# A change to a kernel

A Trainium2 kernel in Tile for eight cores. Each change is traced through the code before it is run; then its result is given, and at the end why.

## The inputs

From the reference program:

~~~python
kernel_name = 'mk_adaln_d2_jaxref_r8_f7acf5'
~~~

The reference program's inputs, by name, type and shape, before any split over the cores:

~~~text
L0_attn_x: bfloat16 [2, 1024, 256]
L0_attn_Wq: bfloat16 [256, 256]
L0_attn_bq: bfloat16 [256]
L0_attn_Wk: bfloat16 [256, 256]
L0_attn_bk: bfloat16 [256]
L0_attn_Wv: bfloat16 [256, 256]
L0_attn_bv: bfloat16 [256]
L0_ffn_gate_w: bfloat16 [64, 256]
L0_ffn_gu_w: bfloat16 [64, 128, 256]
L0_ffn_dp_w: bfloat16 [64, 256, 64]
L0_ffn_sh_gate_w: bfloat16 [64, 256]
L0_ffn_sh_up_w: bfloat16 [64, 256]
L0_ffn_sh_down_w: bfloat16 [256, 64]
L0_ffn_sh_gate1_w: bfloat16 [1, 256]
L0_c: bfloat16 [2, 256]
L0_wmod: bfloat16 [256, 1536]
L1_attn_W_query: bfloat16 [256, 256]
L1_attn_W_key: bfloat16 [256, 256]
L1_attn_W_value: bfloat16 [256, 256]
L1_attn_W_out: bfloat16 [256, 256]
L1_attn_b_out: bfloat16 [256]
L1_ffn_W_q: bfloat16 [256, 128]
L1_ffn_keys: bfloat16 [2, 64, 64]
L1_ffn_down_embed: bfloat16 [512, 256]
L1_ffn_up_embed: bfloat16 [512, 256]
L1_ffn_gate_w: bfloat16 [256, 1024]
L1_ffn_up_w: bfloat16 [256, 1024]
L1_ffn_down_w: bfloat16 [1024, 256]
L1_c: bfloat16 [2, 256]
L1_wmod: bfloat16 [256, 1536]
~~~

## The kernel

This version passes the check below. Parts that the changes do not touch are left out, as marked.

~~~python
import numpy as np
import ml_dtypes
from concourse import mybir
import concourse.bass as bass
F32 = mybir.dt.float32
BF = mybir.dt.bfloat16
FH = mybir.dt.float16
AF = mybir.ActivationFunctionType
ALU = mybir.AluOpType
AX = mybir.AxisListType
ALL = ("core_a", "core_b", "hbm")
GROUPS = [list(range(8))]
def input_shard_spec():
    return {
        "L0_attn_x": (None, ALL, None),
        "L0_ffn_gu_w": (ALL, None, None),
        "L0_ffn_dp_w": (ALL, None, None),
    }
def _token_of_slot():
    m = np.arange(128)
    return 2 * (m % 64) + m // 64
def kernel(tc, ins, outs):
    nc = tc.nc
    out = outs[0]
# ... lines 25 to 46 stand in the diff
        nc.scalar.dma_start(out=xo[64:128], in_=xv[1])
        rows = sb.tile([8, 256], BF, name="rows")
        V.memset(rows[:], 0.0)
        identh = sb.tile([128, 128], FH, name="identh")
# ... lines 51 to 106 stand in the diff
        G.memset(mw[:, 0:896], 0.0)
        G.memset(mw[:, 1024:1920], -1e30)
        V.tensor_copy(mw[:, 896:1024], dneg)
        mask0 = sb.tile([128, 1024], BF, name="mask0")
        V.tensor_copy(mask0[:], mw[:, bass.ds((7 - pid) * 128, 1024)])
        ones1 = sb.tile([1, 128], BF, name="ones1")
        V.memset(ones1[:], 1.0)
# ... lines 114 to 117 left out
        colsp = small(BF)
        for t in range(2):
            PE.transpose(colsp[:, 8 * t:8 * t + 8], rows[0:8, 128 * t:128 * t + 128], ident[0:8, 0:8])
        cols = sb.tile([128, 2, 8], F32, name="cols")
        V.tensor_copy(cols[:].rearrange("p t c -> p (t c)"), colsp[:, 0:16])
        ct = sb.tile([128, 2, 4], F32, name="ct")
        S.activation(ct[:], cols[:, :, 0:4], AF.Tanh, scale=0.5)
        sc = sb.tile([128, 2, 4], F32, name="sc")
        V.scalar_tensor_tensor(out=sc[:], in0=ct[:], scalar=1.0, in1=cols[:, :, 0:4], op0=ALU.add, op1=ALU.mult)
        sch = sb.tile([128, 2, 4], FH, name="sch")
        V.tensor_scalar(out=sch[:], in0=sc[:], scalar1=0.5, scalar2=None, op0=ALU.mult)
        scb = sb.tile([128, 2, 4, 128], FH, name="scb")
        V.tensor_copy(scb[:], sch[:].unsqueeze(3).to_broadcast([128, 2, 4, 128]))
# ... lines 131 to 137 stand in the diff
                for kt in range(2):
                    PE.matmul(p[:, 2 * blk:2 * blk + 2], wmod[L][:, kt, 128 * blk:128 * blk + 128],
# ... lines 140 to 161 stand in the diff
                V.scalar_tensor_tensor(out=t[:, gi].rearrange("p b f -> p (b f)"), in0=s[:], scalar=-1.0, in1=a[:],
                                       op0=ALU.add, op1=ALU.mult)
        def layernorm(x_ap, name):
            st = wk.tile([128, 6], F32, name="lnst")
            V.bn_stats(out=st[:], in_=x_ap)
            mv = wk.tile([128, 2], F32, name="lnmv")
            V.bn_aggr(out=mv[:], in_=st[:])
            ve = wk.tile([128, 1], F32, name="lnve")
            V.tensor_scalar(out=ve[:], in0=mv[:, 1:2], scalar1=1e-5, scalar2=None, op0=ALU.add)
            rs = wk.tile([128, 1], F32, name="lnrs")
            G.tensor_tensor(out=rs[:], in0=ve[:], in1=mhalf[:, 0:1], op=ALU.pow)
            n = wk.tile([128, 256], FH, name="lnn")
            V.tensor_scalar(out=n[:], in0=x_ap, scalar1=mv[:, 0:1], scalar2=rs[:], op0=ALU.subtract, op1=ALU.mult)
            return n
        def normT(n, L, which, b, name, natural=False):
            p = small(FH)
            for kt in range(2):
                PE.transpose(p[:, 128 * kt:128 * kt + 128], n[:, 128 * kt:128 * kt + 128], identh[:])
            hT = wk.tile([128, 2, 128], FH, name=name)
            so, co = (0, 2) if which == 0 else (6, 8)
            for kt in range(2):
                o = hT[:, kt, :]
                i = p[:, 128 * kt:128 * kt + 128]
                if natural:
                    o = o.rearrange("p (u t) -> p t u", t=2)
                    i = i.rearrange("p (t u) -> p t u", t=2)
                if kt == 0:
                    S.activation(o, i, AF.Identity, bias=modc[L][:, so + kt, b:b + 1], scale=modc[L][:, co + kt, b:b + 1])
                else:
                    V.tensor_scalar(out=o, in0=i, scalar1=modc[L][:, co + kt, b:b + 1],
                                    scalar2=modc[L][:, so + kt, b:b + 1], op0=ALU.mult, op1=ALU.add)
            return hT
        def bcast(dst, src, stream, **kw):
            with tc.collective(replica_groups=GROUPS, shared_outs=[dst], sems=1, stream=stream) as cc:
# ... lines 196 to 263 stand in the diff
        shT = sb.tile([128, 2, 128], BF, name="shT")
        shdT = sb.tile([64, 256], BF, name="shdT")
        Mk = sb.tile([128, 2, 2, 128], FH, name="Mk")
        deT = sb.tile([128, 2, 512], BF, name="deT")
        def prep_router():
            p = small(BF, 1024)
            for kt in range(2):
                PE.transpose(p[:, 64 * kt:64 * kt + 64], gwn[:, 128 * kt:128 * kt + 128], ident[0:64, 0:64])
            V.tensor_copy(gwT[:].rearrange("p a b -> p (a b)"), p[:, 0:128])
        def prep_experts():
            i = 0
            for kt in range(2):
                for q in range(2):
                    p = small(BF, 1024)
# ... lines 278 to 290 left out
            for t in range(2):
# ... lines 292 to 296 left out
                else:
                    S.copy(dT[:, :, :, t], p[:, 0:512].rearrange("p (j q) -> p j q", j=4))
            p = small(BF, 1024)
            for kt in range(2):
                PE.transpose(p[:, 128 * kt:128 * kt + 128], shn[:, 128 * kt:128 * kt + 128], ident)
                PE.transpose(p[0:64, 256 + 128 * kt:384 + 128 * kt], shdn[:, kt, :], ident)
# ... lines 303 to 305 left out
        def prep_l1():
            G.memset(wqk[:], 0.0)
            for kt in range(2):
                for i in range(2):
                    G.tensor_copy(wqk[:, kt, :, i, :, 0:16], wqkv[:, kt, i, :].rearrange("p (s h d) -> p s h d", s=8, h=2))
# ... lines 311 to 317 stand in the diff
                for t in range(2):
                    for h in range(2):
                        c0 = 128 * kt + 64 * t
                        PE.matmul(ph[h][:, c0:c0 + 64], wqT[64 * h:64 * h + 64, 128 * kt:128 * kt + 128],
                                  keys[64 * h:64 * h + 64, t, :], start=True, stop=True)
            for h in range(2):
                S.copy(Mk[:].rearrange("p a b c -> p (a b) c")[:, :, 64 * h:64 * h + 64], ph[h][:, 0:256].rearrange("p (a c) -> p a c", c=64))
            for kt in range(2):
                p = small(BF, 1024)
                for q in range(4):
                    PE.transpose(p[:, 128 * q:128 * q + 128], den[:, q, 128 * kt:128 * kt + 128], ident)
                S.copy(deT[:, kt, :], p[:, 0:512])
        Wb = [sb.tile([128, 4, 1024], FH, name=f"Wb{b}") for b in range(2)]
        shp = [sb.tile([64, 128], FH, name=f"shp{b}") for b in range(2)]
        hT2s = []
        def stage_b(b):
            n = layernorm(x1[b][:], "n2")
            hT = normT(n, 0, 1, b, "hTb")
            hT2s.append(hT)
            bcast(HT[b][:], hT[:].rearrange("p a c -> p (a c)"), f"s{b}", repeat="R p f -> S p R f")
            p = small()
            for kt in range(2):
                PE.matmul(p[:, 0:64], hT[:, kt, :], gwT[:, kt, :], start=(kt == 0), stop=(kt == 1))
            lg = wk.tile([128, 64], F32, name="lg")
            V.tensor_copy(lg[:], p[:, 0:64])
            m8 = wk.tile([128, 8], F32, name="m8")
            V.max(out=m8[:], in_=lg[:])
            nm = wk.tile([128, 1], F32, name="nmb")
            V.tensor_scalar(out=nm[:], in0=m8[:, 0:1], scalar1=-1.0, scalar2=None, op0=ALU.mult)
            e = wk.tile([128, 64], F32, name="eb")
            S.activation(e[:], lg[:], AF.Exp, bias=nm[:])
            w = wk.tile([128, 64], F32, name="wb_")
            ws = wk.tile([128, 1], F32, name="wsb")
            V.scalar_tensor_tensor(out=w[:], in0=lg[:], scalar=m8[:, 7:8], in1=e[:], op0=ALU.is_ge, op1=ALU.mult, accum_out=ws[:])
            rw = wk.tile([128, 1], F32, name="rwb")
            V.reciprocal(out=rw[:], in_=ws[:])
            wh = wk.tile([128, 64], FH, name="whb")
            V.tensor_scalar(out=wh[:], in0=w[:], scalar1=rw[:], scalar2=None, op0=ALU.mult)
            pw = small(FH)
            PE.transpose(pw[0:64, 0:128], wh[:], identh[:])
            wT = wk.tile([64, 128], FH, name="wTb")
            V.tensor_copy(wT[:], pw[0:64, 0:128])
            wdst = wd[b][:, :].rearrange("e (r f) -> e r f", r=8)
            bcast(wdst, wT[:], f"s{b}", rearrange="R (S e) f -> S e R f")
# ... lines 362 to 367 stand in the diff
                    lhs = g1b[:, kt, :] if i == 2 else shT[:, kt, 64 * i:64 * i + 64]
                    PE.matmul(p[0:64, 128 * i:128 * i + 128], lhs, hT[:, kt, :], start=(kt == 0), stop=(kt == 1))
# ... lines 370 to 382 stand in the diff
                for j in range(4):
                    gu = big()
                    for g in range(2):
# ... lines 386 to 396 stand in the diff
                        for j in range(4):
                            PE.matmul(dp[:, 256 * r2:256 * r2 + 256], inter[:, j, 128 * (rr + r2):128 * (rr + r2) + 128],
                                      dT[:, j].rearrange("p q t -> p (q t)"), start=(j == 0), stop=(j == 3))
                    r = 4 * c + rr
                    S.copy(part[b][:, r:r + 2, :].rearrange("p a b -> p (a b)"), dp[:])
            bcast(RB[b][:], part[b][:], f"s{b}", rearrange="R p S f -> S p R f")
        def stage_c2(b):
            p = small()
            PE.matmul(p[:, 0:256], shp[b][:], shdT[:], start=True, stop=False)
            for r in range(8):
                PE.matmul(p[:, 0:256], identh[:], RB[b][:, r, :], start=False, stop=(r == 7))
            t = wk.tile([128, 256], F32, name="t2", tag="tf")
            V.tensor_tensor(out=t[:], in0=p[:, 0:256], in1=modg[0][:, 1, b, :], op=ALU.mult)
            V.tensor_tensor(out=x2[b][:], in0=t[:], in1=x1[b][:], op=ALU.add)
        Qd = [sb.tile([64, 8, 128], FH, name=f"Qd{b}") for b in range(2)]
        Kd = [sb.tile([64, 8, 128], FH, name=f"Kd{b}") for b in range(2)]
        Vd = [sb.tile([128, 8, 34], FH, name=f"Vd{b}") for b in range(2)]
        vsrc = [sb.tile([128, 8, 2, 17], FH, name=f"vsrc{b}") for b in range(2)]
        for b in range(2):
            G.memset(vsrc[b][:], 1.0)
        Cd = [sb.tile([128, 8, 32], FH, name=f"Cd{b}") for b in range(2)]
        x3 = [sb.tile([128, 256], F32, name=f"x3{b}") for b in range(2)]
        def stage_d1(b):
            n = layernorm(x2[b][:], "n3")
            hT = normT(n, 1, 0, b, "hTd")
            qk = wk.tile([128, 8, 128], FH, name="qkd", tag="p16", bufs=6)
            p = big()
# ... lines 424 to 431 stand in the diff
            V.tensor_copy(vsrc[b][:, :, :, 0:16], pv[:, 0:256].rearrange("p (s h d) -> p s h d", s=8, h=2))
# ... lines 433 to 457 stand in the diff
            ctx = wk.tile([128, 8, 2, 16], FH, name="ctxd")
            V.tensor_tensor(out=ctx[:], in0=cv[:, :, :, 0:16], in1=rc[:].unsqueeze(3).to_broadcast([128, 8, 2, 16]), op=ALU.mult)
            bcast(Cd[b][:], ctx[:].rearrange("p q h d -> p q (h d)"), f"s{b}", rearrange="R p S f -> S p R f")
        def stage_d3(b):
            p = small(FH)
# ... lines 463 to 474 stand in the diff
        H4 = [HT[b][:].rearrange("p a c -> p (a c)").rearrange("p (k c) -> p k c", k=2) for b in range(2)]
        hT4s = []
        ysum = []
        def stage_e1(b):
            n = layernorm(x3[b][:], "n4")
            hT = normT(n, 1, 1, b, f"hTe{b}", natural=True)
            hT4s.append(hT)
            bcast(H4[b], hT[:], f"s{b}", repeat="R p k c -> S p k (R c)")
        def hperm(ap):
            return ap
        mid = [sb.tile([128, 8, 128], FH, name=f"mid{b}") for b in range(2)]
        sA = [sb.tile([128, 512], F32, name=f"sA{b}") for b in range(2)]
        def slots(hT, kt):
            return hT[:, kt, :].rearrange("p (u t) -> p t u", t=2)
# ... lines 489 to 508 stand in the diff
            for t in range(2):
                hsel = wk.tile([128, 2, 64], FH, name="hsel")
                V.tensor_copy(hsel[:], H4[t][:, :, bass.ds(512 * b + 64 * pid, 64)])
# ... lines 512 to 520 left out
            nm = wk.tile([128, 2], F32, name="nme")
            for t in range(2):
                V.max(out=t8[:, t, :], in_=rr[:, t, :])
            V.tensor_scalar(out=nm[:], in0=t8[:, :, 0], scalar1=-1.0, scalar2=None, op0=ALU.mult)
            for t in range(2):
                S.activation(ex[:, t, :], rr[:, t, :], AF.Exp, bias=nm[:, t:t + 1])
                S.activation(e8[:, t, :], t8[:, t, :], AF.Exp, bias=nm[:, t:t + 1])
            cmb = wk.tile([128, 8, 8], F32, name="cmbe")
            V.tensor_tensor(out=cmb[:], in0=e8[:, 0, :].unsqueeze(2).to_broadcast([128, 8, 8]),
                            in1=e8[:, 1, :].unsqueeze(1).to_broadcast([128, 8, 8]), op=ALU.mult)
            top = wk.tile([128, 8], F32, name="tope")
            V.max(out=top[:], in_=cmb[:].rearrange("p a b -> p (a b)"))
# ... lines 533 to 544 stand in the diff
            V.tensor_tensor(out=dz[:], in0=Z[:], in1=sw[:], op=ALU.subtract)
            V.tensor_tensor(out=W[:, 511:512], in0=W[:, 511:512], in1=dz[:], op=ALU.add)
            a = wk.tile([128, 512], FH, name="ae", tag="slc", bufs=3)
            V.scalar_tensor_tensor(out=a[:], in0=W[:], scalar=rz[:], in1=sA[b][:], op0=ALU.mult, op1=ALU.mult)
            pt = small(FH)
            for q in range(4):
                PE.transpose(pt[:, 128 * q:128 * q + 128], a[:, 128 * q:128 * q + 128], identh[:])
            aT = wk.tile([128, 4, 128], FH, name="aTe")
            S.copy(aT[:].rearrange("p a b -> p (a b)"), pt[:])
            y = small()
            for blk in range(8):
                PE.matmul(y[:, 0:256], mid[b][:, blk, :], dw1[:, blk, :], start=(blk == 0), stop=False)
            for q in range(4):
                PE.matmul(y[:, 0:256], aT[:, q, :], ue[:, q, :], start=False, stop=(q == 3))
            t = wk.tile([128, 256], F32, name="t4", tag="tf")
# ... lines 560 to 579 stand in the diff
        stage_c(0)
        stage_c2(0)
        stage_c(1)
# ... lines 583 to 595 left out
~~~

## The check

Each version is built for the chip and then run in the instruction-level simulator with its race detector on. The run must end, and the outputs must be finite and agree with the reference within bounds. A version can fail by a data race, a semaphore race, a deadlock, NaN or inf, wrong values, a read of memory that it has not written, or a refusal by the build. The simulator fills memory that was never written with NaN and refuses most reads of bytes that still belong to an earlier tile. Tile gives a tile its slot at its first write; tiles of one tag take their slots in the order in which the code first writes them, while other ready work may be reordered; a deadlock over slots is found when the kernel is built.

## Change 1, to the kernel above

~~~diff
--- before.py
+++ after.py
@@ -25,22 +25,39 @@
     V, S, G, PE = nc.vector, nc.scalar, nc.gpsimd, nc.tensor
     tok = _token_of_slot()
     diag_neg = np.where(tok[None, :] > tok[:, None], -1e30, 0.0).astype(ml_dtypes.bfloat16)
-    keep01 = (tok[None, :] >= tok[:, None]).astype(ml_dtypes.bfloat16)
+    diag_negT = np.ascontiguousarray(diag_neg.T)
     ident_np = np.eye(128).astype(ml_dtypes.bfloat16)
-    consts = np.concatenate([ident_np, diag_neg, keep01], axis=1)
+    consts = np.concatenate([ident_np, diag_neg, diag_negT], axis=1)
     consts_d = nc.inline_tensor(consts, name="consts_tab")
     identh_d = nc.inline_tensor(np.eye(128).astype(np.float16), name="identh_tab")
+    aug_np = np.zeros((128, 1), np.float32)
+    aug_np[[80, 112], 0] = 1.0
+    augb_d = nc.inline_tensor(aug_np, name="aug_tab")
     wd = [nc.dram_tensor(f"wd{b}", [8, 1024], FH) for b in range(2)]
     with (
         tc.sbuf_pool(name="sb", bufs=1) as sb,
         tc.sbuf_pool(name="wk", bufs=2) as wk,
         tc.psum_pool(name="psb", bufs=2) as psb,
         tc.psum_pool(name="pss", bufs=4) as pss,
+        tc.manual_schedule(engines={mybir.EngineType.SP}),
     ):
         def big(dt=F32, n=1024):
             return psb.tile([128, n], dt, name="big", tag="big")
         def small(dt=F32, n=512):
             return pss.tile([128, n], dt, name="small", tag="small")
+        warm = sb.tile([128, 2], F32, name="warm")
+        V.memset(warm[:], 0.0)
+        S.activation(warm[:], warm[:], AF.Exp)
+        junk = sb.tile([1, 64], FH, name="junk")
+        ngate = [0]
+        def gate(ap):
+            i = ngate[0]
+            ngate[0] += 1
+            nc.sync.dma_start(out=junk[0:1, i:i + 1], in_=ap)
+        def kt_load(name, ap, ncols):
+            t = sb.tile([128, 2, ncols], BF, name=name)
+            nc.sync.dma_start(out=t[:], in_=ap.rearrange("(t p) c -> p t c", p=128))
+            return t
         xo = sb.tile([128, 2, 256], BF, name="xo")
         xv = ins["L0_attn_x"].rearrange("b (p t) f -> t p b f", t=2)
         nc.sync.dma_start(out=xo[0:64], in_=xv[0])
@@ -51,56 +68,56 @@
         nc.scalar.dma_start(out=identh[:], in_=identh_d[:])
         cst = sb.tile([128, 384], BF, name="cst")
         nc.sync.dma_start(out=cst[:], in_=consts_d[:])
-        ident, dneg, keep = cst[:, 0:128], cst[:, 128:256], cst[:, 256:384]
-        nc.sync.dma_start(out=rows[0:2, :], in_=ins["L0_c"][:, :])
-        nc.sync.dma_start(out=rows[2:4, :], in_=ins["L1_c"][:, :])
+        ident, dneg, dnegT = cst[:, 0:128], cst[:, 128:256], cst[:, 256:384]
+        nc.scalar.dma_start(out=rows[0:2, :], in_=ins["L0_c"][:, :])
+        nc.scalar.dma_start(out=rows[2:4, :], in_=ins["L1_c"][:, :])
         nc.scalar.dma_start(out=rows[4:5, :], in_=ins["L0_attn_bq"].rearrange("(o f) -> o f", o=1))
-        nc.scalar.dma_start(out=rows[5:6, :], in_=ins["L0_attn_bk"].rearrange("(o f) -> o f", o=1))
         nc.scalar.dma_start(out=rows[6:7, :], in_=ins["L0_ffn_sh_gate1_w"][:, :])
         bvrow = sb.tile([1, 512], BF, name="bvrow")
-        nc.scalar.dma_start(out=bvrow[:, 0:256], in_=ins["L0_attn_bv"].rearrange("(o f) -> o f", o=1))
-        nc.scalar.dma_start(out=bvrow[:, 256:512], in_=ins["L1_attn_b_out"].rearrange("(o f) -> o f", o=1))
-        def kload(name, ap, ncols, eng):
-            t = sb.tile([128, 2, ncols], BF, name=name)
-            eng.dma_start(out=t[:], in_=ap.rearrange("(t p) c -> p t c", p=128))
-            return t
-        wmod = []
         w0 = sb.tile([128, 2, 1536], BF, name="wmod0")
         wm0v = ins["L0_wmod"].rearrange("(t p) c -> p t c", p=128)
         nc.sync.dma_start(out=w0[:, :, 0:512], in_=wm0v[:, :, 0:512])
-        wq = kload("wq", ins["L0_attn_Wq"], 256, nc.sync)
-        wkk = kload("wkk", ins["L0_attn_Wk"], 256, nc.scalar)
-        wv = kload("wv", ins["L0_attn_Wv"], 256, nc.scalar)
-        nc.sync.dma_start(out=w0[:, :, 512:1536], in_=wm0v[:, :, 512:1536])
+        wq = kt_load("wq", ins["L0_attn_Wq"], 256)
+        wkk = kt_load("wkk", ins["L0_attn_Wk"], 256)
+        nc.sync.dma_start(out=bvrow[:, 0:256], in_=ins["L0_attn_bv"].rearrange("(o f) -> o f", o=1))
+        nc.sync.dma_start(out=bvrow[:, 256:512], in_=ins["L1_attn_b_out"].rearrange("(o f) -> o f", o=1))
+        wv = kt_load("wv", ins["L0_attn_Wv"], 256)
+        nc.sync.dma_start(out=w0[:, :, 512:768], in_=wm0v[:, :, 512:768])
         gwn = sb.tile([64, 256], BF, name="gwn")
         nc.sync.dma_start(out=gwn[:], in_=ins["L0_ffn_gate_w"][:, :])
         gun = sb.tile([128, 8, 256], BF, name="gun")
-        nc.sync.dma_start(out=gun[:], in_=ins["L0_ffn_gu_w"].rearrange("e g h -> g e h"))
         dpn = sb.tile([128, 8, 2, 64], BF, name="dpn")
-        nc.sync.dma_start(out=dpn[:], in_=ins["L0_ffn_dp_w"].rearrange("e (p t) i -> p e t i", t=2))
         shn = sb.tile([128, 256], BF, name="shn")
-        nc.sync.dma_start(out=shn[0:64, :], in_=ins["L0_ffn_sh_gate_w"][:, :])
-        nc.sync.dma_start(out=shn[64:128, :], in_=ins["L0_ffn_sh_up_w"][:, :])
         shdn = sb.tile([128, 2, 64], BF, name="shdn")
-        nc.sync.dma_start(out=shdn[:], in_=ins["L0_ffn_sh_down_w"].rearrange("(t p) i -> p t i", p=128))
-        w1 = kload("wmod1", ins["L1_wmod"], 1536, nc.sync)
+        def loads_2():
+            nc.sync.dma_start(out=w0[:, :, 768:1536], in_=wm0v[:, :, 768:1536])
+            nc.sync.dma_start(out=shn[0:64, :], in_=ins["L0_ffn_sh_gate_w"][:, :])
+            nc.sync.dma_start(out=shn[64:128, :], in_=ins["L0_ffn_sh_up_w"][:, :])
+            nc.sync.dma_start(out=shdn[:], in_=ins["L0_ffn_sh_down_w"].rearrange("(t p) i -> p t i", p=128))
+        def loads_3():
+            nc.sync.dma_start(out=gun[:], in_=ins["L0_ffn_gu_w"].rearrange("e g h -> g e h"))
+            nc.sync.dma_start(out=dpn[:], in_=ins["L0_ffn_dp_w"].rearrange("e (p t) i -> p e t i", t=2))
+        w1 = sb.tile([128, 2, 1536], BF, name="wmod1")
         wmod = [w0, w1]
         wqkv = sb.tile([128, 2, 3, 256], BF, name="wqkv")
-        for i, nm in enumerate(("query", "key", "value")):
-            nc.sync.dma_start(out=wqkv[:, :, i, :], in_=ins["L1_attn_W_" + nm].rearrange("(t p) c -> p t c", p=128))
-        wo = kload("wo", ins["L1_attn_W_out"], 256, nc.sync)
-        wqn = kload("wqn", ins["L1_ffn_W_q"], 128, nc.sync)
         keys = sb.tile([128, 2, 64], BF, name="keys")
-        for h in range(2):
-            nc.sync.dma_start(out=keys[64 * h:64 * h + 64], in_=ins["L1_ffn_keys"].rearrange("t d k -> d t k"))
         den = sb.tile([128, 4, 256], BF, name="den")
-        nc.sync.dma_start(out=den[:], in_=ins["L1_ffn_down_embed"].rearrange("(t p) h -> p t h", p=128))
-        gw1 = kload("gw1", ins["L1_ffn_gate_w"], 1024, nc.sync)
-        uw1 = kload("uw1", ins["L1_ffn_up_w"], 1024, nc.sync)
         dw1 = sb.tile([128, 8, 256], BF, name="dw1")
-        nc.sync.dma_start(out=dw1[:], in_=ins["L1_ffn_down_w"].rearrange("(t p) h -> p t h", p=128))
         ue = sb.tile([128, 4, 256], BF, name="ue")
-        nc.sync.dma_start(out=ue[:], in_=ins["L1_ffn_up_embed"].rearrange("(t p) h -> p t h", p=128))
+        late = {}
+        def loads_4():
+            for i, nm in enumerate(("query", "key", "value")):
+                nc.sync.dma_start(out=wqkv[:, :, i, :], in_=ins["L1_attn_W_" + nm].rearrange("(t p) c -> p t c", p=128))
+            nc.sync.dma_start(out=w1[:], in_=ins["L1_wmod"].rearrange("(t p) c -> p t c", p=128))
+            late["wo"] = kt_load("wo", ins["L1_attn_W_out"], 256)
+            late["wqn"] = kt_load("wqn", ins["L1_ffn_W_q"], 128)
+            for h in range(2):
+                nc.sync.dma_start(out=keys[64 * h:64 * h + 64], in_=ins["L1_ffn_keys"].rearrange("t d k -> d t k"))
+            nc.sync.dma_start(out=den[:], in_=ins["L1_ffn_down_embed"].rearrange("(t p) h -> p t h", p=128))
+            late["gw1"] = kt_load("gw1", ins["L1_ffn_gate_w"], 1024)
+            late["uw1"] = kt_load("uw1", ins["L1_ffn_up_w"], 1024)
+            nc.sync.dma_start(out=dw1[:], in_=ins["L1_ffn_down_w"].rearrange("(t p) h -> p t h", p=128))
+            nc.sync.dma_start(out=ue[:], in_=ins["L1_ffn_up_embed"].rearrange("(t p) h -> p t h", p=128))
         pid = V.partition_id()
         HT = [sb.tile([128, 8, 256], FH, name=f"HT{b}") for b in range(2)]
         mw = HT[1][:].rearrange("p a c -> p (a c)").bitcast(BF)[:, 0:1920]
@@ -131,7 +148,7 @@
         g1b = sb.tile([128, 2, 64], BF, name="g1b")
         V.tensor_copy(g1b[:], cols[:, :, 6:7].to_broadcast([128, 2, 64]))
         modc = [None, None]
-        modg = [None, None]
+        modg = [sb.tile([128, 2, 2, 256], F32, name=f"modg{L}") for L in range(2)]
         def mod_cols(L, lo, hi, t):
             p = small()
             for blk in range(lo, hi):
@@ -140,22 +157,21 @@
                               sch[:, kt, 2 * L:2 * L + 2], start=(kt == 0), stop=(kt == 1))
             V.tensor_copy(t[:, lo:hi, :].rearrange("p a b -> p (a b)"), p[:, 2 * lo:2 * hi])
             V.tensor_scalar(out=t[:, lo + 2:lo + 4, :], in0=t[:, lo + 2:lo + 4, :], scalar1=1.0, scalar2=None, op0=ALU.add)
-        def mod_prep(L):
-            t = sb.tile([128, 12, 2], F32, name=f"modc{L}")
-            modc[L] = t
-            mod_cols(L, 0, 4, t)
-            mod_cols(L, 6, 10, t)
-        def mod_gates(L):
-            t = sb.tile([128, 2, 2, 256], F32, name=f"modg{L}")
-            modg[L] = t
-            for gi in range(2):
+        def mod_prep(L, parts=((0, 4), (6, 10))):
+            if modc[L] is None:
+                modc[L] = sb.tile([128, 12, 2], F32, name=f"modc{L}")
+            for lo, hi in parts:
+                mod_cols(L, lo, hi, modc[L])
+        def mod_gates(L, which=(0, 1)):
+            t = modg[L]
+            for gi in which:
                 p = small()
                 for b in range(2):
                     for kt in range(2):
                         PE.matmul(p[:, 256 * b:256 * b + 256], scb[:, kt, 2 * L + b, :],
                                   wmod[L][:, kt, 512 + 768 * gi:768 + 768 * gi], start=(kt == 0), stop=(kt == 1))
-                a = wk.tile([128, 512], F32, name="mga", tag="f512", bufs=4)
-                s = wk.tile([128, 512], F32, name="mgs", tag="f512", bufs=4)
+                a = wk.tile([128, 512], F32, name="mga", tag="f512", bufs=3)
+                s = wk.tile([128, 512], F32, name="mgs", tag="f512", bufs=3)
                 S.activation(a[:], p[:], AF.Abs)
                 V.tensor_scalar(out=s[:], in0=p[:], scalar1=0.0, scalar2=2.0, op0=ALU.is_ge, op1=ALU.mult)
                 V.tensor_scalar(out=a[:], in0=a[:], scalar1=0.25, scalar2=None, op0=ALU.max)
@@ -196,68 +212,99 @@
                 (r,) = cc.sems
                 inc = cc.remote_dma_broadcast_einops(dst, src, remote_sem=r, **kw)
                 cc.wait_inc(r, inc, acquire=[dst])
-        KTs = [sb.tile([128, 8, 256], FH, name=f"KT{b}") for b in range(2)]
-        Vs = [sb.tile([128, 8, 256], FH, name=f"Va{b}") for b in range(2)]
+        NN = [sb.tile([128, 8, 256], FH, name=f"NN{b}") for b in range(2)]
+        NT = [sb.tile([128, 8, 256], FH, name=f"NT{b}") for b in range(2)]
         x1 = [sb.tile([128, 256], F32, name=f"x1{b}") for b in range(2)]
-        mod_prep(0)
+        xg = [sb.tile([128, 256], F32, name=f"xg{b}") for b in range(2)]
+        wkT = sb.tile([128, 2, 256], BF, name="wkT")
         QTs = []
+        hTa = []
         def stage_a1(b):
             n = layernorm(xo[:, b, :], f"n{b}")
-            hT = normT(n, 0, 0, b, "hTa")
-            kT = wk.tile([128, 2, 128], FH, name="kTa")
-            p = small()
-            for m in range(2):
-                for kt in range(2):
-                    PE.matmul(p[:, 128 * m:128 * m + 128], wkk[:, kt, 128 * m:128 * m + 128], hT[:, kt, :],
-                              start=(kt == 0), stop=(kt == 1))
-            for m in range(2):
-                S.activation(kT[:, m, :], p[:, 128 * m:128 * m + 128], AF.Identity, bias=cols[:, m, 5:6])
-            bcast(KTs[b][:], kT[:].rearrange("p a c -> p (a c)"), f"s{b}", repeat="R p f -> S p R f")
-            p = small()
-            PE.matmul(p[:, 0:256], ones1[:], bvrow[:, 0:256], start=True, stop=False)
-            for kt in range(2):
-                PE.matmul(p[:, 0:256], hT[:, kt, :], wv[:, kt, :], start=False, stop=(kt == 1))
-            vv = wk.tile([128, 256], FH, name="vva")
-            V.tensor_copy(vv[:], p[:, 0:256])
-            bcast(Vs[b][:], vv[:], f"s{b}", repeat="R p f -> S p R f")
-            qT = wk.tile([128, 2, 128], FH, name="qTa")
+            bcast(NN[b][:], n[:], f"s{b}", repeat="R p f -> S p R f")
+            p = small(FH)
+            for kt in range(2):
+                PE.transpose(p[:, 128 * kt:128 * kt + 128], n[:, 128 * kt:128 * kt + 128], identh[:])
+            nT = wk.tile([128, 256], FH, name="nTa", tag="t16", bufs=8)
+            V.tensor_copy(nT[:], p[:, 0:256])
+            bcast(NT[b][:], nT[:], f"s{b}", repeat="R p f -> S p R f")
+            hTa.append(nT)
+        def stage_a_wk():
+            p = small(BF, 1024)
+            for kt in range(2):
+                for m in range(2):
+                    PE.transpose(p[:, 256 * m + 128 * kt:256 * m + 128 * kt + 128], wkk[:, kt, 128 * m:128 * m + 128], ident)
+            V.tensor_copy(wkT[:].rearrange("p a b -> p (a b)"), p[:, 0:512])
+        def stage_aq(b):
+            hT = wk.tile([128, 2, 128], FH, name="hTa", tag="t16", bufs=8)
+            for kt in range(2):
+                V.tensor_scalar(out=hT[:, kt, :], in0=hTa[b][:, 128 * kt:128 * kt + 128], scalar1=modc[0][:, 2 + kt, b:b + 1],
+                                scalar2=modc[0][:, kt, b:b + 1], op0=ALU.mult, op1=ALU.add)
+            q1 = wk.tile([128, 2, 128], FH, name="q1a", tag="t16", bufs=8)
             p = small()
             for m in range(2):
                 for kt in range(2):
                     PE.matmul(p[:, 128 * m:128 * m + 128], wq[:, kt, 128 * m:128 * m + 128], hT[:, kt, :],
                               start=(kt == 0), stop=(kt == 1))
+            V.tensor_scalar(out=q1[:, 0, :], in0=p[:, 0:128], scalar1=cols[:, 0, 4:5], scalar2=None, op0=ALU.add)
+            S.activation(q1[:, 1, :], p[:, 128:256], AF.Identity, bias=cols[:, 1, 4:5])
+            q2 = wk.tile([128, 2, 128], FH, name="q2a", tag="t16", bufs=8)
+            p = small()
             for m in range(2):
-                V.tensor_scalar(out=qT[:, m, :], in0=p[:, 128 * m:128 * m + 128], scalar1=cols[:, m, 4:5],
-                                scalar2=None, op0=ALU.add)
-            QTs.append(qT)
+                for kt in range(2):
+                    PE.matmul(p[:, 128 * m:128 * m + 128], wkT[:, kt, 128 * m:128 * m + 128], q1[:, kt, :],
+                              start=(kt == 0), stop=(kt == 1))
+            V.tensor_scalar(out=q2[:, 0, :], in0=p[:, 0:128], scalar1=modc[0][:, 2, b:b + 1], scalar2=None, op0=ALU.mult)
+            S.activation(q2[:, 1, :], p[:, 128:256], AF.Identity, scale=modc[0][:, 3, b:b + 1])
+            QTs.append(q2)
+        def stage_ag(b):
+            sab = wk.tile([128, 2, 128], FH, name="sab", tag="t16", bufs=8)
+            V.tensor_copy(sab[:], modc[0][:, 0:2, b:b + 1].to_broadcast([128, 2, 128]))
+            p = small()
+            PE.matmul(p[:, 0:256], ones1[:], bvrow[:, 0:256], start=True, stop=False)
+            for kt in range(2):
+                PE.matmul(p[:, 0:256], sab[:, kt, :], wv[:, kt, :], start=False, stop=(kt == 1))
+            t = wk.tile([128, 256], F32, name="tga", tag="tf")
+            V.tensor_tensor(out=t[:], in0=p[:, 0:256], in1=modg[0][:, 0, b, :], op=ALU.mult)
+            G.tensor_tensor(out=xg[b][:], in0=t[:], in1=xo[:, b, :], op=ALU.add)
         def stage_a2(b):
             sp = big()
             for c in range(2):
                 PE.matmul(sp[:, 512 * c:512 * c + 512], ident, mask0[:, 512 * c:512 * c + 512], start=True, stop=False)
                 for kt in range(2):
                     PE.matmul(sp[:, 512 * c:512 * c + 512], QTs[b][:, kt, :],
-                              KTs[b][:, 4 * c:4 * c + 4, 128 * kt:128 * kt + 128], start=False, stop=(kt == 1))
+                              NT[b][:, 4 * c:4 * c + 4, 128 * kt:128 * kt + 128], start=False, stop=(kt == 1))
             mx = wk.tile([128, 1], F32, name="mxa")
             V.tensor_reduce(out=mx[:], in_=sp[:], op=ALU.max, axis=AX.X)
             nm = wk.tile([128, 1], F32, name="nma")
             V.tensor_scalar(out=nm[:], in0=mx[:], scalar1=-1.0 / 16, scalar2=None, op0=ALU.mult)
             P = wk.tile([128, 1024], FH, name="Pa", tag="p16", bufs=6)
-            dn = wk.tile([128, 1], F32, name="dna")
-            S.activation(P[:], sp[:], AF.Exp, bias=nm[:], scale=1.0 / 16, accum_out=dn[:])
-            rd = wk.tile([128, 1], F32, name="rda")
-            V.reciprocal(out=rd[:], in_=dn[:])
+            dn = wk.tile([128, 2], F32, name="dna")
             PT = wk.tile([128, 8, 128], FH, name="PTa", tag="p16", bufs=6)
             pt = big(FH)
-            for k in range(8):
-                PE.transpose(pt[:, 128 * k:128 * k + 128], P[:, 128 * k:128 * k + 128], identh[:])
-            V.tensor_copy(PT[:, 0:4].rearrange("p a b -> p (a b)"), pt[:, 0:512])
-            S.copy(PT[:, 4:8].rearrange("p a b -> p (a b)"), pt[:, 512:1024])
             yp = small()
-            for k in range(8):
-                PE.matmul(yp[:, 0:256], PT[:, k, :], Vs[b][:, k, :], start=(k == 0), stop=(k == 7))
+            for c in range(2):
+                S.activation(P[:, 512 * c:512 * c + 512], sp[:, 512 * c:512 * c + 512], AF.Exp, bias=nm[:], scale=1.0 / 16,
+                             accum_out=dn[:, c:c + 1])
+                for k in range(4 * c, 4 * c + 4):
+                    PE.transpose(pt[:, 128 * k:128 * k + 128], P[:, 128 * k:128 * k + 128], identh[:])
+                V.tensor_copy(PT[:, 4 * c:4 * c + 4].rearrange("p a b -> p (a b)"), pt[:, 512 * c:512 * c + 512])
+            ds = wk.tile([128, 1], F32, name="dsa")
+            V.tensor_tensor(out=ds[:], in0=dn[:, 0:1], in1=dn[:, 1:2], op=ALU.add)
+            rd = wk.tile([128, 1], F32, name="rda")
+            V.reciprocal(out=rd[:], in_=ds[:])
+            for m in range(2):
+                for k in range(8):
+                    PE.matmul(yp[:, 128 * m:128 * m + 128], NN[b][:, k, 128 * m:128 * m + 128], PT[:, k, :], start=(k == 0), stop=(k == 7))
+            pn = wk.tile([128, 2, 128], FH, name="pna", tag="t16", bufs=8)
+            V.tensor_scalar(out=pn[:, 0, :], in0=yp[:, 0:128], scalar1=modc[0][:, 2, b:b + 1], scalar2=None, op0=ALU.mult)
+            S.activation(pn[:, 1, :], yp[:, 128:256], AF.Identity, scale=modc[0][:, 3, b:b + 1])
+            y2 = small()
+            for kt in range(2):
+                PE.matmul(y2[:, 0:256], pn[:, kt, :], wv[:, kt, :], start=(kt == 0), stop=(kt == 1))
             t = wk.tile([128, 256], F32, name="tya", tag="tf")
-            V.scalar_tensor_tensor(out=t[:], in0=yp[:, 0:256], scalar=rd[:], in1=modg[0][:, 0, b, :], op0=ALU.mult, op1=ALU.mult)
-            V.tensor_tensor(out=x1[b][:], in0=t[:], in1=xo[:, b, :], op=ALU.add)
+            V.scalar_tensor_tensor(out=t[:], in0=y2[:, 0:256], scalar=rd[:], in1=modg[0][:, 0, b, :], op0=ALU.mult, op1=ALU.mult)
+            V.tensor_tensor(out=x1[b][:], in0=t[:], in1=xg[b][:], op=ALU.add)
         gT = sb.tile([128, 2, 4, 2, 2, 64], BF, name="gT")
         dT = sb.tile([128, 4, 128, 2], BF, name="dT")
         gwT = sb.tile([128, 2, 64], BF, name="gwT")
@@ -311,7 +358,7 @@
             p = small(BF, 1024)
             wqT = sb.tile([128, 256], BF, name="wqT")
             for kt in range(2):
-                PE.transpose(p[:, 128 * kt:128 * kt + 128], wqn[:, kt, :], ident)
+                PE.transpose(p[:, 128 * kt:128 * kt + 128], late["wqn"][:, kt, :], ident)
             S.copy(wqT[:], p[:, 0:256])
             ph = [small(), small()]
             for kt in range(2):
@@ -362,6 +409,8 @@
             wsrc = wd[b][:, :].rearrange("(j e) f -> e j f", e=2)
             for e2 in range(2):
                 nc.sync.dma_start(out=Wb[b][64 * e2:64 * e2 + 64], in_=wsrc[e2].partition_broadcast(64))
+        def stage_bs(b):
+            hT = hT2s[b]
             p = small()
             for i in range(3):
                 for kt in range(2):
@@ -370,13 +419,15 @@
             sg = wk.tile([64, 128], F32, name="sgb")
             S.activation(sg[:], p[0:64, 256:384], AF.Tanh, scale=0.5)
             sl = wk.tile([64, 128], F32, name="slb")
-            S.activation(sl[:], p[0:64, 0:128], AF.Silu)
+            S.activation(sl[:], p[0:64, 0:128], AF.Tanh, scale=0.5)
+            t1 = wk.tile([64, 128], F32, name="tshb1")
+            V.scalar_tensor_tensor(out=t1[:], in0=sl[:], scalar=1.0, in1=p[0:64, 0:128], op0=ALU.add, op1=ALU.mult)
             t = wk.tile([64, 128], F32, name="tshb")
-            V.scalar_tensor_tensor(out=t[:], in0=sg[:], scalar=1.0, in1=sl[:], op0=ALU.add, op1=ALU.mult)
-            V.scalar_tensor_tensor(out=shp[b][:], in0=p[0:64, 128:256], scalar=0.5, in1=t[:], op0=ALU.mult, op1=ALU.mult)
-        part = Vs
-        RB = KTs
-        x2 = [sb.tile([128, 256], F32, name=f"x2{b}") for b in range(2)]
+            V.scalar_tensor_tensor(out=t[:], in0=sg[:], scalar=1.0, in1=t1[:], op0=ALU.add, op1=ALU.mult)
+            V.scalar_tensor_tensor(out=shp[b][:], in0=p[0:64, 128:256], scalar=0.25, in1=t[:], op0=ALU.mult, op1=ALU.mult)
+        part = NN
+        RB = NT
+        x2 = xg
         def stage_c(b):
             for c in range(2):
                 inter = wk.tile([128, 4, 512], FH, name="inter")
@@ -386,11 +437,13 @@
                         for kt in range(2):
                             PE.matmul(gu[:, 512 * g:512 * g + 512], gT[:, kt, j, g].rearrange("p e i -> p (e i)"),
                                       HT[b][:, 4 * c:4 * c + 4, 128 * kt:128 * kt + 128], start=(kt == 0), stop=(kt == 1))
+                    th = wk.tile([128, 512], F32, name="thc", bufs=3)
+                    S.activation(th[:], gu[:, 0:512], AF.Tanh, scale=0.5)
                     sl = wk.tile([128, 512], FH, name="slc", bufs=3)
-                    S.activation(sl[:], gu[:, 0:512], AF.Silu)
-                    m1 = wk.tile([128, 512], FH, name="m1c", bufs=4)
-                    V.tensor_tensor(out=m1[:], in0=gu[:, 512:1024], in1=sl[:], op=ALU.mult)
-                    V.tensor_tensor(out=inter[:, j, :], in0=m1[:], in1=Wb[b][:, j, 512 * c:512 * c + 512], op=ALU.mult)
+                    V.scalar_tensor_tensor(out=sl[:], in0=th[:], scalar=1.0, in1=gu[:, 0:512], op0=ALU.add, op1=ALU.mult)
+                    V.scalar_tensor_tensor(out=inter[:, j, :], in0=gu[:, 512:1024], scalar=0.5, in1=sl[:], op0=ALU.mult, op1=ALU.mult)
+                    (G if j % 2 else V).tensor_tensor(out=inter[:, j, :], in0=inter[:, j, :],
+                                                      in1=Wb[b][:, j, 512 * c:512 * c + 512], op=ALU.mult)
                 for rr in range(0, 4, 2):
                     dp = small()
                     for r2 in range(2):
@@ -424,8 +477,8 @@
             for s in range(8):
                 for kt in range(2):
                     PE.matmul(p[:, 128 * s:128 * s + 128], wqk[:, kt, s].rearrange("p i h d -> p (i h d)"), hT[:, kt, :], start=(kt == 0), stop=(kt == 1))
-            V.tensor_copy(qk[:, 0:4].rearrange("p a b -> p (a b)"), p[:, 0:512])
-            S.copy(qk[:, 4:8].rearrange("p a b -> p (a b)"), p[:, 512:1024])
+            V.tensor_scalar(out=qk[:, 0:4].rearrange("p a b -> p (a b)"), in0=p[:, 0:512], scalar1=augb[:, 0:1], scalar2=None, op0=ALU.add)
+            S.activation(qk[:, 4:8].rearrange("p a b -> p (a b)"), p[:, 512:1024], AF.Identity, bias=augb[:, 0:1])
             pv = small()
             for kt in range(2):
                 PE.matmul(pv[:, 0:256], hT[:, kt, :], wqkv[:, kt, 2, :], start=(kt == 0), stop=(kt == 1))
@@ -433,25 +486,51 @@
             bcast(Qd[b][:], qk[0:64], f"s{b}", rearrange="R p S f -> S p R f")
             bcast(Kd[b][:], qk[64:128], f"s{b}", rearrange="R p S f -> S p R f")
             bcast(Vd[b][:], vsrc[b][:].rearrange("p s h d -> p s (h d)"), f"s{b}", rearrange="R p S f -> S p R f")
+        augb = sb.tile([128, 1], F32, name="augb")
+        nc.scalar.dma_start(out=augb[:], in_=augb_d[:])
+        nmx = [sb.tile([128, 2, 32], FH, name=f"nmx{i}") for i in range(3)]
+        for t in nmx:
+            G.memset(t[:], 0.0)
         def stage_d2(b):
             cp = small()
             PE.matmul(cp[:, 0:272], zrow[:, 0:128], zrow[:, 0:272], start=True, stop=False)
-            for kb in range(8):
-                nq = 1024 - 128 * kb
+            for qb in range(8):
+                nk = qb + 1
+                pm = wk.tile([128, 2, 2], F32, name="pmd", bufs=3)
+                nch = (nk + 3) // 4
+                for ch in range(nch):
+                    kbs = range(4 * ch, min(nk, 4 * ch + 4))
+                    w = 128 * len(kbs)
+                    for h in range(2):
+                        rl = slice(32 * h, 32 * h + 17)
+                        sp = small()
+                        diag = kbs[-1] == qb
+                        PE.matmul(sp[:, 0:w], Qd[b][rl, qb, :], Kd[b][rl, kbs[0]:kbs[-1] + 1, :], start=True, stop=not diag)
+                        if diag:
+                            PE.matmul(sp[:, w - 128:w], ident, dneg, start=False, stop=True)
+                        V.tensor_reduce(out=pm[:, h, ch:ch + 1], in_=sp[:, 0:w], op=ALU.max, axis=AX.X)
+                nx = nmx[qb % 3]
+                if nch == 2:
+                    V.scalar_tensor_tensor(out=nx[:, :, 16], in0=pm[:, :, 0], scalar=1.0, in1=pm[:, :, 1], op0=ALU.mult, op1=ALU.max)
+                    V.tensor_scalar(out=nx[:, :, 16], in0=nx[:, :, 16], scalar1=-1.0, scalar2=None, op0=ALU.mult)
+                else:
+                    V.tensor_scalar(out=nx[:, :, 16], in0=pm[:, :, 0], scalar1=-1.0, scalar2=None, op0=ALU.mult)
+                mr = small()
+                PE.matmul(mr[0:64, 0:128], nx[:].rearrange("p h c -> p (h c)"), identh[:], start=True, stop=True)
+                qa = wk.tile([64, 128], FH, name="qad", bufs=3)
+                V.tensor_tensor(out=qa[:], in0=mr[0:64, 0:128], in1=Qd[b][:, qb, :], op=ALU.add)
                 for h in range(2):
-                    sp = big()
-                    rl = slice(32 * h, 32 * h + 16)
-                    for q0 in range(0, nq, 512):
-                        w = min(512, nq - q0)
-                        PE.matmul(sp[:, q0:q0 + w], Kd[b][rl, kb, :],
-                                  Qd[b][rl, kb + q0 // 128:kb + (q0 + w) // 128, :], start=True, stop=True)
-                    P = wk.tile([128, 1024], BF, name="Pd", tag="p16", bufs=6)
-                    S.activation(P[:, 0:nq], sp[:, 0:nq], AF.Exp, scale=0.25)
-                    G.tensor_tensor(out=P[:, 0:128], in0=P[:, 0:128], in1=keep, op=ALU.mult)
-                    for qb in range(kb, 8):
+                    rl = slice(32 * h, 32 * h + 17)
+                    st = big()
+                    for kb in range(nk):
+                        PE.matmul(st[:, 128 * kb:128 * kb + 128], Kd[b][rl, kb, :], qa[rl, :], start=True, stop=(kb < qb))
+                    PE.matmul(st[:, 128 * qb:128 * qb + 128], ident, dnegT, start=False, stop=True)
+                    P = wk.tile([128, 1024], FH, name="Pd", tag="p16", bufs=6)
+                    S.activation(P[:, 0:128 * nk], st[:, 0:128 * nk], AF.Exp, scale=0.25)
+                    for kb in range(nk):
                         c0 = 34 * qb + 17 * h
-                        PE.matmul(cp[:, c0:c0 + 17], P[:, 128 * (qb - kb):128 * (qb - kb) + 128],
-                                  Vd[b][:, kb, 17 * h:17 * h + 17], start=False, stop=(kb == 7 and h == 1))
+                        PE.matmul(cp[:, c0:c0 + 17], P[:, 128 * kb:128 * kb + 128],
+                                  Vd[b][:, kb, 17 * h:17 * h + 17], start=False, stop=(qb == 7 and kb == 7 and h == 1))
             cv = cp[:, 0:272].rearrange("p (q h d) -> p q h d", q=8, h=2)
             rc = wk.tile([128, 8, 2], F32, name="rcd")
             V.reciprocal(out=rc[:], in_=cv[:, :, :, 16])
@@ -463,12 +542,12 @@
             cf = Cd[b][:].rearrange("p r f -> p (r f)")
             for kt in range(2):
                 PE.transpose(p[:, 128 * kt:128 * kt + 128], cf[:, 128 * kt:128 * kt + 128], identh[:])
-            cT = wk.tile([128, 2, 128], FH, name="cTd")
+            cT = wk.tile([128, 2, 128], FH, name="cTd", tag="t16", bufs=8)
             V.tensor_copy(cT[:].rearrange("p a b -> p (a b)"), p[:, 0:256])
             po = small()
             PE.matmul(po[:, 0:256], ones1[:], bvrow[:, 256:512], start=True, stop=False)
             for kt in range(2):
-                PE.matmul(po[:, 0:256], cT[:, kt, :], wo[:, kt, :], start=False, stop=(kt == 1))
+                PE.matmul(po[:, 0:256], cT[:, kt, :], late["wo"][:, kt, :], start=False, stop=(kt == 1))
             t = wk.tile([128, 256], F32, name="t3", tag="tf")
             V.tensor_tensor(out=t[:], in0=po[:, 0:256], in1=modg[1][:, 0, b, :], op=ALU.mult)
             V.tensor_tensor(out=x3[b][:], in0=t[:], in1=x2[b][:], op=ALU.add)
@@ -489,20 +568,27 @@
         def stage_e2(b):
             hT = hT4s[b]
             g, u = big(), big()
-            for wt, dst in ((gw1, g), (uw1, u)):
+            for wt, dst in ((late["gw1"], g), (late["uw1"], u)):
                 for blk in range(8):
                     for kt in range(2):
                         PE.matmul(dst[:, 128 * blk:128 * blk + 128], wt[:, kt, 128 * blk:128 * blk + 128],
                                   slots(hT, kt), start=(kt == 0), stop=(kt == 1))
             sl = wk.tile([128, 1024], FH, name="sle", tag="p16", bufs=6)
-            S.activation(sl[:], g[:], AF.Silu)
-            V.tensor_tensor(out=mid[b][:].rearrange("p a c -> p (a c)"), in0=u[:], in1=sl[:], op=ALU.mult)
+            for c in range(2):
+                cs = slice(512 * c, 512 * c + 512)
+                th = wk.tile([128, 512], F32, name="the", tag="thc", bufs=3)
+                S.activation(th[:], g[:, cs], AF.Tanh, scale=0.5)
+                V.scalar_tensor_tensor(out=sl[:, cs], in0=th[:], scalar=1.0, in1=g[:, cs], op0=ALU.add, op1=ALU.mult)
+                V.scalar_tensor_tensor(out=mid[b][:, 4 * c:4 * c + 4].rearrange("p a c -> p (a c)"), in0=u[:, cs], scalar=0.5,
+                                       in1=sl[:, cs], op0=ALU.mult, op1=ALU.mult)
             pa = small()
-            hs = wk.tile([128, 2, 128], FH, name="hse")
+            hs = wk.tile([128, 2, 128], FH, name="hse", tag="t16", bufs=8)
             for kt in range(2):
                 V.tensor_copy(hs[:, kt, :].rearrange("p (t u) -> p t u", t=2), slots(hT, kt))
                 PE.matmul(pa[:], hs[:, kt, :], deT[:, kt, :], start=(kt == 0), stop=(kt == 1))
-            S.activation(sA[b][:], pa[:], AF.Silu)
+            th = wk.tile([128, 512], F32, name="the2", tag="thc", bufs=3)
+            S.activation(th[:], pa[:], AF.Tanh, scale=0.5)
+            V.scalar_tensor_tensor(out=sA[b][:], in0=th[:], scalar=1.0, in1=pa[:], op0=ALU.add, op1=ALU.mult)
         pidv = V.snap(pid) if False else pid
         def stage_e3(b):
             rp = small()
@@ -533,12 +619,14 @@
             Z = wk.tile([128, 1], F32, name="Ze")
             V.tensor_reduce(out=Z[:], in_=top[:], op=ALU.add, axis=AX.X)
             rz = wk.tile([128, 1], F32, name="rze")
-            V.reciprocal(out=rz[:], in_=Z[:])
-            E = wk.tile([128, 8, 64], F32, name="Ee", tag="f512", bufs=4)
+            z2 = wk.tile([128, 1], F32, name="z2e")
+            V.tensor_scalar(out=z2[:], in0=Z[:], scalar1=2.0, scalar2=None, op0=ALU.mult)
+            V.reciprocal(out=rz[:], in_=z2[:])
+            E = wk.tile([128, 8, 64], F32, name="Ee", tag="f512", bufs=3)
             V.tensor_tensor(out=E[:], in0=ex[:, 0, 0:8].unsqueeze(2).to_broadcast([128, 8, 64]),
                             in1=ex[:, 1, :].unsqueeze(1).to_broadcast([128, 8, 64]), op=ALU.mult)
             Ef = E[:].rearrange("p a b -> p (a b)")
-            W = wk.tile([128, 512], F32, name="We", tag="f512", bufs=4)
+            W = wk.tile([128, 512], F32, name="We", tag="f512", bufs=3)
             sw = wk.tile([128, 1], F32, name="swe")
             V.scalar_tensor_tensor(out=W[:], in0=Ef, scalar=top[:, 7:8], in1=Ef, op0=ALU.is_ge, op1=ALU.mult, accum_out=sw[:])
             dz = wk.tile([128, 1], F32, name="dze")
@@ -560,20 +648,38 @@
             V.tensor_tensor(out=t[:], in0=y[:, 0:256], in1=modg[1][:, 1, b, :], op=ALU.mult)
             xb = wk.tile([128, 256], BF, name="xbe")
             V.tensor_tensor(out=xb[:], in0=t[:], in1=x3[b][:], op=ALU.add)
-            OB = KTs[b][:].bitcast(BF)
+            OB = NT[b][:].bitcast(BF)
             bcast(OB, xb[:], f"s{b}", repeat="R p f -> S p R f")
             ov = out[b].rearrange("(r u t) f -> t u r f", t=2, u=64)
             nc.sync.dma_start(out=ov[0], in_=OB[0:64])
             nc.scalar.dma_start(out=ov[1], in_=OB[64:128])
         stage_a1(0)
         stage_a1(1)
-        mod_gates(0)
+        gate(NN[0][0:1, 0, 0:1])
+        gate(NT[0][0:1, 0, 0:1])
+        loads_2()
+        gate(NN[1][0:1, 0, 0:1])
+        gate(NT[1][0:1, 0, 0:1])
+        loads_3()
+        stage_a_wk()
+        mod_prep(0, ((0, 4),))
+        stage_aq(0)
+        stage_aq(1)
+        mod_gates(0, (0,))
+        stage_ag(0)
+        stage_ag(1)
+        stage_a2(0)
         prep_router()
-        stage_a2(0)
+        mod_prep(0, ((6, 10),))
         stage_a2(1)
+        stage_b(0)
         prep_experts()
-        stage_b(0)
         stage_b(1)
+        stage_bs(0)
+        stage_bs(1)
+        gate(HT[1][0:1, 0, 0:1])
+        loads_4()
+        mod_gates(0, (1,))
         mod_prep(1)
         mod_gates(1)
         prep_l1()
~~~

### Trace

1. Hunks in order.
 - Constants: `diag_negT` replaces `keep01`, `aug_tab` is new, `manual_schedule` covers SP, and `warm`, `junk`, `gate` and `kt_load` are added.
 - Loads: `rows` moves to the scalar queue and row 5 is dropped. Weights are grouped into `loads_2..4`, with `late` as a dict.
 - `modg` is allocated early, `mod_prep` and `mod_gates` run in parts, and tag f512 goes from 4 to 3.
 - Layer 0 attention broadcasts `n` and its transpose into `NN`/`NT`. New: `wkT`, `xg`, tag t16 (8 slots).
 - `wqn` goes through `late`. `stage_bs` is split off, Silu becomes Tanh, and `part/RB/x2` become `NN/NT/xg`.
 - `stage_c` multiplies in place, alternating V and G. `stage_d1` adds `augb`. `stage_d2` is rewritten with a row maximum.
 - `stage_d3`, `e2`, `e3` change tags, `late` names, Tanh and a factor 2. The call order changes.

2. Does any first read of `w0` precede its load? `mod_prep(0, ((0, 4),))` reads columns 0..511, loaded first. `mod_gates(0, (0,))` reads 512..767, loaded before `gwn`. Blocks 6..9 read 768..1279 and gate 1 reads 1280..1535, both from `loads_2`, which is called before them. `w1`, `late["wo"]`, `late["wqn"]`, `late["gw1"]` and `late["uw1"]` are filled by `loads_4()`, called before `mod_prep(1)` and `prep_l1()`. `gun`, `dpn`, `shn` and `shdn` precede `prep_experts()`. All are covered.

3. Row 5 of `rows` is no longer loaded. `V.memset(rows[:], 0.0)` covers all eight rows, so the transpose reads zeros, and the only reader of column 5 (the key bias) is deleted. The key bias adds the same amount to every score of a query, so softmax drops it.

4. Can SP, kept in program order, block itself? Its order is initial loads, gates on `NN[0]`, `NT[0]`, `loads_2`, gates on `NN[1]`, `NT[1]`, `loads_3`, the `Wb` copies of `stage_b(0)` and `stage_b(1)`, the gate on `HT[1]`, then `loads_4`. The first gates need the `stage_a1` broadcasts, which need `xo`, `identh` and the layernorm only. `Wb[0]` needs `wd[0]`, hence `stage_b(0)`, which needs `gwn` (before the gates), `w0` (through `loads_2`) and `wv`, `wq`, `wkk`, all earlier on SP. `HT[1]` needs `stage_b(1)`. Nothing before `loads_4` consumes what `loads_4` brings. No cycle appears in this order.

5. The gates add DMA reads of `NN`, `NT` and `HT[1]`; peers overwrite `NT` and `HT[1]` later. Could a peer's write of `RB = NT` overtake `gate(NT[0][0:1, 0, 0:1])`? The destination is given as `shared_outs=[dst]`, so the collective knows the buffer and its local readers, the gate included. A peer also reaches its `stage_c` broadcast only after every core's `stage_b`, itself after `stage_a2`. `junk` gets columns 0..4 from five gates, all different and within 64.

6. Layer 0 algebra. `stage_a_wk` puts the transpose of `wkk[:, kt, 128m..]` at `256 * m + 128 * kt`, so `wkT[:, m, 128kt..]` has the Wk output channel on the partitions. `q2` contracts over it and yields Wk·q; multiplying by modc 2,3 gives the scale. The shift gives a term constant per query and drops. On the value side `yp` is the transposed P·n, scaled, then times `wv`. The shift and bias go through `xg = (bv + shift·Wv)·gate + xo`, valid because the weights sum to one; `rd` is applied to `y2` only. `NN` has tokens on partitions and `NT` features, as the operands need.

7. Banks in `stage_a2`: `yp` holds two groups in one bank, m=0 closed at k=7 before m=1 opens. The Trainium skill's PSUM page says a first matmul clears the bits and keeps the data, so columns 0..127 survive. `pt` is written for c=1 while V may read c=0 in the same bank; Tile serializes same-bank accesses of two engines within one tile. `dn` columns 0 and 1 are both written before `ds`.

8. Tag t16, eight slots: first writes are nT0, nT1, hT0, q1, q2 (b=0), hT1, q1, q2 (b=1). The ninth, `sab` for b=0, needs one slot freed: nT0's readers, for one, are the `NT[0]` broadcast and `stage_aq(0)`, both earlier. `pna` for b=0 takes any free slot: hT and q1 of both b are finished in `stage_aq`, and the `sab` pair takes at most two of those four. The `cTd` pair takes slots whose readers precede `stage_d3`. f512 with three slots: `mga`, `mgs`, then `mga` of the next trip, then `mgs`, which waits for the first `mga`, whose reader is already issued. It drains.

9. `xg` doubles as `x2`: `stage_c2` writes it after `stage_a2` has read it into `x1`, and `x1` is its own input, so the order is a tracked dependency. `G.tensor_tensor` for `xg` has SBUF inputs `t` and `xo`, legal for GpSimd. In `stage_c`, G multiplies `inter` by `Wb`, both SBUF.

10. `stage_d2`, qb=0: nk=1, nch=1, w=128; scores plus `dneg`, pm[:, h, 0], negated into column 16 of `nx`. qb=4: nch=2; chunk 0 has w=512 and no diagonal, chunk 1 has w=128 with the mask. qb=7: chunk 1 covers kb 4..7, w=512, mask at 384..511. Each chunk used is written, and pm[:, :, 1] is read only when `nch == 2`. `nmx` is zeroed by G, so `mr` sees no NaN.

11. Do the augmented rows meet? `aug_np` is one at partitions 80 and 112, and `qk[64:128]` becomes `Kd`, giving rows 16 and 48, which is 32h+16. The padding rows of Q are zero through `wqk`'s memset, so the first score matmul over 17 rows is unchanged; in `qa` the same rows hold -max. Then exp(0.25(s-max)) is at most about one. `dnegT` is [key, query], matching `st`. An fp16 rounding of the maximum cancels with the ones column of `vsrc`.

12. Groups in `st`: for qb=7, kb=0..6 open and close; kb=7 starts with `stop=(kb < qb)` false, and the mask matmul adds to those columns at once, their bits still set. Other columns keep data. `cp` was opened by `zrow` over 272 columns, and all later matmuls use `start=False`, in a bank no other tile shares. `cp` keeps one small slot while `sp` and `mr` rotate through three.

13. Do different row tiles share a bank at once? The heads write separate `sp` and `st` tiles. Within one tile, a 17-row matmul at row 32h is followed by a 128-row identity matmul. The skill's collision concerns different row tiles of one tiling mode; here the second spans all rows, and its TensorE page has matmuls start and complete in program order.

14. Tanh forms: (1+tanh(x/2))·x is twice silu. `stage_bs` collects 2·2 and multiplies by 0.25; `stage_c` and `mid` multiply by 0.5; `sA` keeps the 2 and `rz` is 1/(2Z), while `dz` still uses Z. Every V instruction has one PSUM tensor at most (`in1=gu` with `th` in SBUF, then `in0=gu` with `sl`).

15. Space: `thc` adds 6 KiB and `wkT` 1 KiB, against 4 KiB of `m1c`, 2 KiB of f512 and several separate 512-byte tags merged into t16. Growth is small. PSUM pools are unchanged.

16. Every followed suspicion closes. The riskiest new access is the mask accumulation into `st` after a bank-clearing start, closed by `stop=(kb < qb)` and the immediately following `start=False` matmul; next are the gate reads, closed by `shared_outs=[dst]`. The forecast is a pass, the remaining doubt lying in the SP ordering with the left-out calls at the end.

Verdict before the run: it passes the check (chance of passing: 77 in 100).

### Result

The version passed the check.

## Why change 1 passed

A near version read memory that it had not written, or went out of bounds:

~~~text
concourse.bass_interp.WorkerFailure: Worker process crashed during simulation: 2 (exit code 1), 5 (exit code 1), 6 (exit code 1), 8 (exit code 1)
Worker 2 raised RuntimeError: Attempt to read data for sbuf tensor shT_193 (id: 54) accessed memory that's uninitialized
(The other workers' errors are in this exception's `raised`, and on stderr.)
~~~

From that version to this one:

~~~diff
--- before.py
+++ after.py
@@ -410,4 +410,6 @@
             for e2 in range(2):
                 nc.sync.dma_start(out=Wb[b][64 * e2:64 * e2 + 64], in_=wsrc[e2].partition_broadcast(64))
+        def stage_bs(b):
+            hT = hT2s[b]
             p = small()
             for i in range(3):
@@ -674,4 +676,6 @@
         prep_experts()
         stage_b(1)
+        stage_bs(0)
+        stage_bs(1)
         gate(HT[1][0:1, 0, 0:1])
         loads_4()
~~~

The change moves `prep_experts()` from before `stage_b(0)` to after it. In the earlier passing kernel that early call protected the shared-expert matmuls, which stood inside `stage_b` and read `lhs = g1b[:, kt, :] if i == 2 else shT[:, kt, 64 * i:64 * i + 64]`.

In the near version those matmuls still stood in `stage_b`. `stage_b(0)` therefore read `shT` before the code that fills it had been traced. The copy into `shT` is among left-out lines, but its source, the transposes of `shn`, is printed in `prep_experts`. A tile dependency can only follow a write already traced, so nothing made the read wait. The message names exactly this: worker 2 read `shT_193`, "uninitialized". The errors of workers 5, 6 and 8 are not printed.

Here `def stage_bs(b):` cuts those matmuls out, and `stage_bs(0)` and `stage_bs(1)` come after `prep_experts()`. `hT = hT2s[b]` keeps the operand valid: tag `hTb` has two slots and only two tiles, so neither is reused. `shp` is first read in `stage_c2`, later still.

The deciding rule, that a first read must follow its write in the code's order, comes from the code and the message.

The trace in hindsight. The forecast was right. No step decided this risk: step 2 placed the loads of `shn` and `shdn` before `prep_experts()`, but no step asked whether `prep_experts()` still precedes the reader of `shT`, and step 14 treats only the arithmetic of `stage_bs`. Step 16 ranked the mask accumulation in `st` as riskiest, while the near version broke at `shT`. The pass settles, for the simulator, the doubt left in step 16 about SP order with the left-out calls, and the space sum that step 15 left open. Chip behaviour was not run.

To carry over. When a call that fills a tile is moved later in the call list, list every reader of each tile it fills and check that each reader, including one inside another stage function, is still called after it.
